# A change to a kernel

A Trainium2 kernel in raw Bass. Each change is traced through the code before it is run; then its result is given, and at the end why.

## The inputs

The reference program's inputs, by name, type and shape:

~~~text
x: float32 [2500, 256]
src: int32 [40000]
dst: int32 [40000]
edge_attr_64: float32 [40000, 64]
edge_type_8: int32 [40000]
edge_weight: float32 [40000]
L0_gnn_basis: float32 [4, 256, 256]
L0_gnn_comp: float32 [8, 4]
L0_gnn_loop_weight: float32 [256, 256]
L0_gnn_bias_param: float32 [256]
L0_ffn_router_w1: float32 [256, 128]
L0_ffn_router_b1: float32 [128]
L0_ffn_router_w2: float32 [128, 6]
L0_ffn_router_b2: float32 [6]
L0_ffn_expert_w1: float32 [6, 256, 256]
L0_ffn_expert_b1: float32 [6, 256]
L0_ffn_expert_w2: float32 [6, 256, 256]
L0_ffn_expert_b2: float32 [6, 256]
L0_ffn_expert_w3: float32 [6, 256, 256]
L0_ffn_expert_b3: float32 [6, 256]
L1_gnn_Wq: float32 [256, 256]
L1_gnn_bq: float32 [256]
L1_gnn_Wk: float32 [256, 256]
L1_gnn_bk: float32 [256]
L1_gnn_Wv: float32 [256, 256]
L1_gnn_bv: float32 [256]
L1_gnn_We: float32 [64, 32]
L1_gnn_be: float32 [32]
L1_gnn_Wo: float32 [256, 256]
L1_gnn_bo: float32 [256]
L1_gnn_ln1_g: float32 [256]
L1_gnn_ln1_b: float32 [256]
L1_gnn_ln2_g: float32 [256]
L1_gnn_ln2_b: float32 [256]
L1_gnn_W1: float32 [256, 1024]
L1_gnn_b1: float32 [1024]
L1_gnn_W2: float32 [1024, 256]
L1_gnn_b2: float32 [256]
L1_gnn_alpha: float32 [1]
L1_gnn_beta: float32 [1]
L1_ffn_router_w: float32 [8, 256]
L1_ffn_w1: float32 [8, 256, 256]
L1_ffn_b1: float32 [8, 256]
L1_ffn_w2: float32 [8, 256, 256]
L1_ffn_b2: float32 [8, 256]
~~~

## The kernel

This version passes the check below. Parts that the changes do not touch are left out, as marked.

~~~python
from contextlib import ExitStack
import concourse.bass as bass
from concourse import mybir
P = 128
N = 2500
NT = -(-N // P)
NP = NT * P
BT = 4
BLK = BT * P
NB = NP // BLK
D = 256
DK = D // P
# ... lines 13 to 72 left out
def windows(nc, engine, g, i, first=0):
    _, at = nc.values_load_multi_w_load_instructions(
        g.win[0:1, ds(i * G + first, G)], engines=[engine], min_val=0, max_val=NP,
        skip_runtime_bounds_check_because="a window starts at an edge's node, or at NP")
    return at
def ds(a, n):
    return bass.ds(a, n)
# ... lines 80 to 96 left out
def stage_load(nc, d, g):
    with ExitStack() as ctx:
# ... lines 99 to 108 left out
        with nc.Block(no_gpsimd_drain=True) as block:
            @block.sync
            def _(sp):
                sp.dma_start(ahead[:, :], d.line).then_inc(line_loaded, 16)
                for dst, src in ((g.dstI[:, :], d.dst), (g.typI[:, :], d.typ), (g.srcI[:, 0:ET], d.src), (g.ew[:, :], d.ew)):
# ... lines 114 to 150 left out
def stage_sort(nc, d, g):
    RN = 512
    with ExitStack() as ctx:
# ... lines 154 to 167 left out
        place = m.sb("place", [P, 1], I32)
# ... lines 169 to 177 left out
        with nc.Block(no_gpsimd_drain=True) as block:
            @block.gpsimd
            def _(pool):
                with pool.If(pool.value_load(g.flags[0:1, 0:1], min_val=0, max_val=1)):
# ... lines 182 to 184 left out
                    with pool.Fori(0, ET) as t:
                        pool.wait_ge(rec_ready, t + 1)
                        settle(pool)
                        nc.gpsimd.indirect_dma_start(d.sorted[:, :], bass.IndirectOffsetOnAxis(ap=place[:, 0:1], axis=0),
# ... lines 189 to 211 left out
            def _(dve):
                with dve.If(dve.value_load(g.flags[0:1, 0:1], min_val=0, max_val=1)):
# ... lines 214 to 249 left out
                    with dve.Fori(0, ET) as i:
# ... lines 251 to 258 left out
                        nc.vector.tensor_tensor(place[:, :], part[:, 0:1], rank[:, ds(i, 1)], ALU.add)
                        for c, from_ in enumerate((g.srcI, g.dstI, g.typI, g.ew)):
# ... lines 261 to 266 left out
                    with dve.Fori(0, ET) as i:
                        dve.wait_ge(back, i * 16 + 16)
                        for c, to in enumerate((g.srcI, g.dstI, g.typI, g.ew)):
# ... lines 270 to 308 left out
RINGC = 9
# ... lines 310 to 314 left out
B0 = (2,) * 10
# ... lines 316 to 318 left out
NB0 = len(B0)
READY_AFTER = [min((NG // NT + 1) * T0[b + 1], NG - 1) for b in range(NB0)]
# ... lines 321 to 333 left out
def stage_tables(nc, d, g):
    with ExitStack() as ctx:
# ... lines 336 to 380 left out
        place = {chunk: c for c, chunk in enumerate(made)}
# ... lines 382 to 390 left out
        with nc.Block(no_gpsimd_drain=True) as block:
            @block.gpsimd
            def _(pool):
# ... lines 394 to 402 left out
                nc.gpsimd.memset(g.srcI[:, ET:KS + G], 0).then_inc(shapes_ready, 1)
# ... lines 404 to 410 left out
            def _(dve):
# ... lines 412 to 443 left out
                def take(tile, j):
                    c = place[tile, j]
# ... lines 446 to 537 left out
                nc.vector.scalar_tensor_tensor(out=g.idx0[:, 0:ET], in0=g.srcI[:, 0:ET], scalar=float(NREL), in1=g.typI[:, :],
# ... lines 539 to 573 left out
                with dve.If(over):
                    with dve.Fori(0, XS) as k:
# ... lines 576 to 578 left out
                        nc.vector.tensor_copy(g.srcI[:, ds(k + ET, 1)], g.srcI[:, ds(tl, 1)]).then_inc(moved, 1)
                    dve.wait_ge(moved, XS)
            @block.scalar
            def _(act):
# ... lines 583 to 588 left out
                def take(tile, j):
                    c = place[tile, j]
# ... lines 591 to 619 left out
            def _(pe):
# ... lines 621 to 625 left out
                def chunk(tile, j):
# ... lines 627 to 629 left out
                    c = place[tile, j]
# ... lines 631 to 695 left out
def index_copies(nc, act, g, ixs, got, copied, i, slots=range(G)):
    for b in slots:
        act.wait_ge(got[b], i * 16 + 16)
        settle(act)
        nc.scalar.copy(ixs[:, b:b + 1], g.srcI[:, ds(i * G + (G + b), 1)]).then_inc(copied, 1)
def first_indices(nc, g, ixs, copied):
    for b in range(G):
        nc.scalar.copy(ixs[:, b:b + 1], g.srcI[:, b:b + 1]).then_inc(copied, 1)
def gathers(nc, pool, g, ring, ixs, table, got, copied, free, per, i):
    for b in range(G):
# ... lines 706 to 708 left out
        nc.gpsimd.indirect_dma_start(ring[:, b, :], None, table[:, :],
                                     bass.IndirectOffsetOnAxis(ap=ixs[:, b:b + 1], axis=0)).then_inc(got[b], 16)
# ... lines 711 to 717 left out
def stage_all_windows0(nc, d, g):
    with ExitStack() as ctx:
# ... lines 720 to 728 left out
        with nc.Block(no_gpsimd_drain=True) as block:
# ... lines 730 to 739 left out
            def _(pool):
                nc.gpsimd.memset(zero[:, :], 0.0).then_inc(zero_ready, 1)
                pool.wait_ge(zeroed, 32)
                with pool.Fori(0, KS) as i:
                    pool.wait_ge(copied, i + 1)
                    settle(pool)
                    nc.gpsimd.indirect_dma_start(hg[:, :], None, d.h[:, :],
                                                 bass.IndirectOffsetOnAxis(ap=ixs[:, 0:1], axis=0)).then_inc(got, 16)
# ... lines 748 to 772 left out
        m.clear()
        nc.all_engine_barrier(sem_only=True)
def gates_dve(nc, dve, g, r, t, i, n, psL, bias, last, bt=BT):
    def red(out, op):
        t.mark(nc.vector.tensor_reduce(out, r.p[:, :, 0:n], AX.X, op))
        t.wait(dve)
    def spread(v):
        return v.unsqueeze(2).to_broadcast([P, bt, n])
    if bias is None:
        t.mark(nc.vector.tensor_copy(r.p[:, :, :], psL))
    else:
        t.mark(nc.vector.tensor_tensor(r.p[:, :, :], psL, bias.unsqueeze(1).to_broadcast([P, bt, n]), ALU.add))
    t.wait(dve)
    red(r.m[:, :, 0], ALU.max)
    nc.vector.tensor_tensor(r.p[:, :, :], r.p[:, :, :], spread(r.m[:, :, 0]), ALU.subtract).then_inc(r.shifted, 1)
    dve.wait_ge(r.p_ready, last * i + 1)
    red(r.m[:, :, 0], ALU.add)
    t.mark(nc.vector.reciprocal(r.m[:, :, 1], r.m[:, :, 0]))
    t.wait(dve)
    t.mark(nc.vector.tensor_tensor(r.p[:, :, :], r.p[:, :, :], spread(r.m[:, :, 1]), ALU.mult))
    t.wait(dve)
    for j in range(2):
        red(r.m[:, :, j], ALU.max)
        t.mark(nc.vector.tensor_tensor(r.k[:, j, :, :], r.p[:, :, :], spread(r.m[:, :, j]), ALU.is_equal))
        t.wait(dve)
        t.mark(nc.vector.tensor_tensor(r.k[:, j, :, :], r.k[:, j, :, :], g.rev[:, 0:n].unsqueeze(1).to_broadcast([P, bt, n]), ALU.mult))
        t.wait(dve)
        t.mark(nc.vector.tensor_reduce(r.m[:, :, 2], r.k[:, j, :, :], AX.X, ALU.max))
        t.wait(dve)
        t.mark(nc.vector.tensor_tensor(r.k[:, j, :, :], r.k[:, j, :, :], spread(r.m[:, :, 2]), ALU.is_equal))
        t.wait(dve)
        if j == 0:
            t.mark(nc.vector.scalar_tensor_tensor(out=r.p[:, :, :], in0=r.k[:, 0, :, :], scalar=-2.0, in1=r.p[:, :, :],
                                                  op0=ALU.mult, op1=ALU.add))
            t.wait(dve)
def mix_dve(nc, dve, r, t, n, g1, g2, done, bt=BT):
    def spread(v):
        return v.unsqueeze(2).to_broadcast([P, bt, n])
    nc.vector.tensor_tensor(r.k[:, 0, :, :], r.k[:, 0, :, :], spread(g1), ALU.mult)
    t.mark(nc.vector.tensor_tensor(r.k[:, 1, :, :], r.k[:, 1, :, :], spread(g2), ALU.mult))
    t.wait(dve)
    nc.vector.tensor_tensor(r.gate[:, :, :], r.k[:, 0, :, :], r.k[:, 1, :, :], ALU.add).then_inc(done, 1)
def vec(g, name, k=0):
    c = COL[name][0] + k
    return g.cols[:, c:c + 1]
def row(g, name):
    return g.rows[:, ROW[name][0]:ROW[name][1]]
BEGIN0 = (8.50, 18.21, 26.73, 38.53, 45.39, 52.68, 59.85, 67.35, 74.08, 80.63)
PACE0 = (12.94, 10.92, 15.34, 11.02, 11.48, 10.69, 10.69, 10.36, 10.73, 11.53)
GROUP0 = {
    "PE": (("group", 0.127),),
    "DVE": (("halves", 0.124), ("prepare", 0.781),),
    "ACT": (("odd", -0.018),),
    "SP": (("store", 2.347),),
}
BLOCK0 = {
    "PE": (("turn", 0, 0.199), ("hidden", 0, 0.252), ("A", 0, 0.281), ("logits", 0, 0.297), ("A", 1, 0.304), ("B", 0, 0.338),
           ("A", 2, 0.364), ("gateT", 0, 0.365), ("B", 1, 0.372), ("A", 3, 0.382), ("bias", 0, 0.435), ("C", 0, 0.464), ("C", 1, 0.489),
           ("B", 2, 0.497), ("A", 4, 0.569), ("B", 3, 0.622), ("C", 2, 0.646), ("A", 5, 0.679), ("C", 3, 0.703), ("B", 4, 0.735),
           ("B", 5, 0.753), ("C", 4, 0.829), ("q", 2, 0.864), ("C", 5, 0.900), ("turn2", 0, 1.255), ("q", 3, 1.298), ("q", 0, 1.306),
           ("q", 1, 1.351)),
    "DVE": (("norm", 0, -0.000), ("normed", 0, 0.078), ("gates", 0, 0.303), ("C", 0, 0.509), ("C", 1, 0.583), ("C", 2, 0.654),
           ("C", 3, 0.797), ("C", 4, 0.847), ("C", 5, 0.897), ("addx", 0, 1.023), ("post", 0, 1.030), ("post1", 0, 1.066),
           ("post2", 0, 1.142), ("q", 0, 1.286), ("q", 1, 1.286), ("rest", 0, 1.341), ("q", 3, 1.344), ("low", 0, 1.492),
           ("biases", 0, 1.528), ("q", 2, 1.605)),
    "ACT": (("std", 0, 0.017), ("turn", 0, 0.211), ("hidden", 0, 0.239), ("A", 0, 0.281), ("gates", 0, 0.288), ("A", 1, 0.304),
           ("gateT", 0, 0.309), ("B", 0, 0.338), ("A", 2, 0.364), ("B", 1, 0.372), ("A", 3, 0.382), ("bias", 0, 0.424), ("B", 2, 0.497),
           ("A", 4, 0.569), ("B", 3, 0.622), ("A", 5, 0.679), ("B", 4, 0.735), ("B", 5, 0.753), ("std1", 0, 1.042), ("std2", 0, 1.095),
           ("turn2", 0, 1.287), ("high", 0, 1.327), ("mid", 0, 1.377)),
    "SP": (("kv", 0, 1.675), ("q3", 0, 1.684), ("xu", 0, 2.404)),
}
def order0(groups, engine):
    out = []
    for b in range(NB0):
        out += [(BEGIN0[b] + PACE0[b] * place, what, b, e) for what, e, place in BLOCK0[engine] if what != "q" or e < B0[b]]
    for i in range(groups):
        out += [(i + place, what, i, 0) for what, place in GROUP0[engine]]
    out.sort(key=lambda piece: piece[0])
    return [piece[1:] for piece in out]
def stage_sums_experts(nc, d, g, redo):
    with ExitStack() as ctx:
        p = "re0" if redo else "ex0"
        m = Mem(nc, ctx, p)
        if not redo:
            hg = m.sb("hg", [P, RING0, D])
            oh = m.sb("oh", [P, 3, TP, WG])
            part = m.sb("part", [WG, SUMS, D])
            odd = m.sb("odd", [WG, 2, D])
            qrow = m.sb("qrow", [P, WQ])
            dT16 = m.sb("dT16", [P, 3, P], BF16)
            rep = m.sb("rep", [P, 2, SG, H])
            dT = m.sb("dT", [P, 2, P])
            mk = m.sb("mk", [P, 4, MK], BF16)
            db = m.sb("db", [WQ, 2, TP * P], BF16)
            ohT = m.sb("ohT", [WQ, 2, TP * P], BF16)
            boB = m.sb("boB", [P, DK, P])
            ne = m.sb("ne", [P, 2, P])
        stat = m.sb("stat", [P, BT0, 6])
        mv = m.sb("mv", [P, BT0, 2])
        std = m.sb("std", [P, BT0])
        rstd = m.sb("rstd", [P, BT0])
        stat2 = m.sb("stat2", [P, BT0, 6])
        mv2 = m.sb("mv2", [P, BT0, 2])
        std2 = m.sb("std2", [P, BT0])
        rstd2 = m.sb("rstd2", [P, BT0])
        r = Names()
        r.p, r.m, r.k, r.gate, r.gateT = (m.sb("r_p", [P, BT0, E0]), m.sb("r_m", [P, BT0, 4]), m.sb("r_k", [P, 2, BT0, E0]),
                                          m.sb("gate", [P, BT0, E0]), m.sb("gateT", [E0, BLK0]))
        r.shifted, r.p_ready = m.cleared_sem("shifted"), m.cleared_sem("p_ready")
        xn = m.sb("xn", [P, BT0, D])
        xn2 = m.sb("xn2", [P, BT0, D])
        xT = m.sb("xT", [P, DK, BLK0])
        x2T = m.sb("x2T", [P, DK, BLK0])
        rhT = m.sb("rhT", [P, BLK0])
        h1 = m.sb("h1", [P, 2, DK, BLK0])
        h2 = m.sb("h2", [P, 2, DK, BLK0])
        acc = m.sb("acc", [P, BT0, D])
        qkv = m.sb("qkv", [P, BT0, 3 * D])
        q3 = m.sb("q3", [P, BT0, 3, D], BF16)
        rest = xn2
        psG = m.ps("psG", [P, 512])
        psW = m.ps("psW", [P, 2, 512])
        psH = m.ps("psH", [P, 3, 512])
        psC = m.ps("psC", [P, 2 * BT0, D])
        psD, psM = (psC[:, 2 * j:2 * j + 2, :].rearrange("p a c -> p (a c)") for j in range(2))
        turns = psW[:, 0, :].rearrange("p (k c) -> p k c", k=DK)
        mixed = psW[:, 0, :].rearrange("p (t c) -> p t c", t=BT0)
        got = [] if redo else [m.cleared_sem(f"got{b}") for b in range(RING0)]
        oh_stored, db_got, ohT_stored, mk_stored = ([] if redo else [m.cleared_sem(f"{name}{j}") for j in range(n)]
                                                    for name, n in (("oh_stored", 3), ("db_got", 2), ("ohT_stored", 2), ("mk_stored", 4)))
        names = ("oh_ready", "summed", "odd_ready", "part_ready", "stored", "joined", "filled", "qrow_ready", "grp_turned", "grp_ready", "grp_stored", "rep_ready",
                 "rep_turned", "dT_ready", "ne_ready", "cut_ready", "ohT_ready", "boB_ready", "bo_made", "ab_ready",
                 "biased", "xu_stored", "x_loaded", "sums_loaded",
                 "norm_chain", "gate_chain", "post_chain", "var_ready", "std_ready", "var2_ready", "std2_ready", "xn_ready", "xn2_ready",
                 "turned", "turned2", "xT_ready", "x2T_ready", "hidden", "rhT_ready", "logits", "gate_ready", "gate_turned", "gateT_ready",
                 "bias_mixed", "acc_ready", "acc_free", "half_made", "half_ready", "c_ready", "c_used", "qkv_made", "qkv_ready",
                 "high_ready", "rest_ready", "mid_ready", "q3_ready", "kv_stored", "q3_stored", "later")
        s = Names()
        (s.oh_ready, s.summed, s.odd_ready, s.part_ready, s.stored, s.joined, s.filled, s.qrow_ready, s.grp_turned, s.grp_ready, s.grp_stored, s.rep_ready,
         s.rep_turned, s.dT_ready, s.ne_ready, s.cut_ready, s.ohT_ready, s.boB_ready, s.bo_made, s.ab_ready,
         s.biased, s.xu_stored, s.x_loaded, s.sums_loaded,
         s.norm_chain, s.gate_chain, s.post_chain, s.var_ready, s.std_ready, s.var2_ready, s.std2_ready, s.xn_ready, s.xn2_ready,
         s.turned, s.turned2, s.xT_ready, s.x2T_ready, s.hidden, s.rhT_ready, s.logits, s.gate_ready, s.gate_turned, s.gateT_ready,
         s.bias_mixed, s.acc_ready, s.acc_free, s.half_made, s.half_ready, s.c_ready, s.c_used, s.qkv_made, s.qkv_ready,
         s.high_ready, s.rest_ready, s.mid_ready, s.q3_ready, s.kv_stored, s.q3_stored, s.later) = (m.cleared_sem(n) for n in names)
        CH = [min(P, TP * NG - c * P) for c in range(-(-TP * NG // P))]
        LAST = NB0 - 1
# ... lines 920 to 928 left out
        orders = {engine: order0(0 if redo else NG, engine) for engine in ("PE", "DVE", "ACT", "SP")}
        half = {}
        for what, b, e in orders["PE"]:
            if what in ("A", "B"):
                half[what, b, e] = len(half)
        assert [v for v in orders["PE"] if v[0] in ("A", "B")] == [v for v in orders["ACT"] if v[0] in ("A", "B")]
        before, last = {}, None
        for what, b, e in orders["PE"]:
# ... lines 937 to 947 left out
        with nc.Block(no_gpsimd_drain=True) as block:
            @block.gpsimd
            def _(pool):
                if not redo:
# ... lines 952 to 962 left out
                    for t in range(TE):
                        if t >= RING0 and t % TP == 0:
                            pool.wait_ge(s.summed, (t - RING0) // TP + 1)
                        nc.gpsimd.indirect_dma_start(hg[:, t % RING0, :], None, d.h[:, :],
                                                     bass.IndirectOffsetOnAxis(ap=g.idx0[:, t:t + 1], axis=0)).then_inc(got[t % RING0], 16)
# ... lines 968 to 973 left out
            def _(dve):
# ... lines 975 to 1038 left out
                def norm(b):
                    t = Tally(s.norm_chain, b, 3)
                    dve.wait_ge(s.sums_loaded, 16 * (NB0 if redo else b + 1))
                    if redo:
                        dve.wait_ge(s.x_loaded, 16 * NB0)
# ... lines 1044 to 1123 left out
                def program(_):
# ... lines 1125 to 1142 left out
                    for what, b, e in orders["DVE"]:
# ... lines 1144 to 1165 left out
                        if what == "biases":
# ... lines 1167 to 1234 left out
            def _(pe):
# ... lines 1236 to 1319 left out
                def program(_):
# ... lines 1321 to 1330 left out
                    for what, b, e in orders["PE"]:
# ... lines 1332 to 1368 left out
            def _(sp):
# ... lines 1370 to 1397 left out
                def program(_):
                    if redo:
                        for b in range(NB0):
# ... lines 1401 to 1403 left out
                        sp.wait_ge(s.sums_loaded, 16 * NB0)
# ... lines 1405 to 1413 left out
                    for what, b, e in orders["SP"]:
# ... lines 1415 to 1443 left out
                        if what == "xu":
# ... lines 1445 to 1453 left out
                    sp.wait_ge(s.kv_stored, 16 * NB0)
                    sp.wait_ge(s.q3_stored, 16 * NB0)
                    sp.wait_ge(s.xu_stored, 32 * NB0)
# ... lines 1457 to 1470 left out
SLOT1 = {
    "PE": (("sums", -0.271), ("feat", -0.236), ("cols", -0.027), ("turnS", 0.247), ("carry", 0.444), ("turnR", 0.580), ("ends", 0.830), ("ques", 0.900)),
    "DVE": (("carry", -0.498), ("add", -0.280), ("sub", -0.216), ("rows", -0.102), ("halves", 0.049), ("weigh", 0.145), ("max0", 0.160), ("scan", 0.184), ("max1", 0.229), ("mul", 0.311), ("back", 0.449), ("red", 0.629)),
    "ACT": (("odd", -0.123), ("exp", 0.044), ("pw", 0.245), ("feat", 0.502), ("scale", 1.507)),
    "SP": (("loadE", -0.087), ("loadQ", 0.100), ("store", 0.737), ("masks", 0.950)),
}
BLOCK1 = {
    "PE": (("att", 0, -0.093), ("wo", 0, 0.425), ("turnN", 0, 1.334), ("f", 0, 2.377), ("f", 1, 2.442), ("f", 2, 2.513), ("y", 0, 2.976),
# ... lines 1479 to 1483 left out
    "DVE": (("att", 0, -0.202), ("wo", 0, 0.407), ("norm", 0, 5.512), ("logits", 0, 6.502), ("mix", 0, 6.996), ("C", 0, 7.608),
# ... lines 1485 to 1490 left out
    "SP": (("out", 0, 14.900),),
# ... lines 1492 to 1494 left out
def order1(slots, engine):
    out = []
    for b in range(NC):
        at = start1(b, slots)
        if engine == "SP":
            out.append((at - 1, "load", b, min(max(at - 1 - LAG, 0), NG)))
        out += [(at + place, what, b, e) for what, e, place in BLOCK1[engine]]
    for i in range(slots):
        out += [(i + place, what, i, 0) for what, place in SLOT1[engine]]
    out.sort(key=lambda piece: piece[0])
    return [piece[1:] for piece in out]
def stage_attention(nc, d, g, redo):
    with ExitStack() as ctx:
        m = Mem(nc, ctx, "rea" if redo else "att")
        if not redo:
            kv = m.sb("kv", [P, RINGC * TP, 2 * D + H])
# ... lines 1511 to 1521 left out
            ends = m.sb("ends", [1, 2, H + P])
# ... lines 1523 to 1555 left out
        kv_got = [] if redo else [m.cleared_sem(f"kv_got{b}") for b in range(RINGC)]
# ... lines 1557 to 1561 left out
        names = ("filled", "q_ready", "ep_made", "ep_ready", "added", "product", "reduced", "s_ready", "turned", "scanned", "m_ready",
                 "ends_turned", "rows_chain", "rows_ready", "cols_made", "cols_ready", "first_in", "r_ready", "r_turned", "d_ready", "p_ready",
                 "fac_in", "fac_ready", "pw_ready", "pv_ready", "carried", "crow_ready", "summed", "odd_ready", "part_ready", "stored", "joined",
                 "den_chain", "att_ready", "att_turned", "aT_ready", "a_made", "u_ready", "norm_chain", "var_ready", "std_ready", "xn_ready",
                 "turned2", "xT_ready", "h_made", "h_ready", "y_made", "y_used", "x_ready", "norm3_chain", "var3_ready", "std3_ready", "xn3_ready",
                 "turned3", "x3T_ready", "logits", "gate_chain", "gate_ready", "gate_turned", "gateT_ready", "bias_mixed", "acc_ready",
                 "a1_made", "h1_ready", "c_ready", "c_used", "out_ready", "out_stored")
        s = Names()
        (s.filled, s.q_ready, s.ep_made, s.ep_ready, s.added, s.product, s.reduced, s.s_ready, s.turned, s.scanned, s.m_ready,
         s.ends_turned, s.rows_chain, s.rows_ready, s.cols_made, s.cols_ready, s.first_in, s.r_ready, s.r_turned, s.d_ready, s.p_ready,
         s.fac_in, s.fac_ready, s.pw_ready, s.pv_ready, s.carried, s.crow_ready, s.summed, s.odd_ready, s.part_ready, s.stored, s.joined,
         s.den_chain, s.att_ready, s.att_turned, s.aT_ready, s.a_made, s.u_ready, s.norm_chain, s.var_ready, s.std_ready, s.xn_ready,
         s.turned2, s.xT_ready, s.h_made, s.h_ready, s.y_made, s.y_used, s.x_ready, s.norm3_chain, s.var3_ready, s.std3_ready, s.xn3_ready,
         s.turned3, s.x3T_ready, s.logits, s.gate_chain, s.gate_ready, s.gate_turned, s.gateT_ready, s.bias_mixed, s.acc_ready,
         s.a1_made, s.h1_ready, s.c_ready, s.c_used, s.out_ready, s.out_stored) = (m.cleared_sem(n) for n in names)
        psF, psL = psT[0:1, 0:P], psT[0:1, P:2 * P]
        psCol, psCarry = psT[:, P:P + 2], psT[0:1, P + 4:P + 4 + H * VW]
        orders = {engine: order1(0 if redo else SLOTS, engine) for engine in SLOT1}
        assert redo or all(e > DONE_AFTER[b] for what, b, e in orders["SP"] if what == "load")
        bank, before, last = {}, {}, {}
        used_at, held, when = [-3, -2, -1], set(), 0
        for what, b, e in orders["PE"]:
            for unit in {"att": ("turnA",), "wo": ("wo",), "turnN": ("turnN",), "f": ("f",), "turnX": ("turnX",), "A": ("A",),
                         "logits": ("logits",), "mix": ("gateT", "bias"), "C": ("C",), "y": ("y",)}.get(what, ()):
                when += 1
                if unit == "y" and e > 0:
                    if e == FK - 1:
                        held.clear()
                        used_at[bank["y", b, 0]] = when
                    continue
                n = min((n for n in range(3) if n not in held), key=lambda n: used_at[n])
                if unit == "y":
                    held.add(n)
                used_at[n] = when
                bank[unit, b, e] = n
                before[unit, b, e] = last.get(n)
                last[n] = (unit, b, e)
        def drained(unit, b, e):
            return {"turnA": (s.aT_ready, b + 1), "wo": (s.u_ready, b + 1), "turnN": (s.xT_ready, b + 1), "f": (s.h_ready, b * FK + e + 1),
                    "y": (s.y_used, b + 1), "turnX": (s.x3T_ready, b + 1), "A": (s.h1_ready, 2 * (b * E1 + e) + 2),
                    "logits": (s.gate_chain, b * 21 + 1), "gateT": (s.gateT_ready, b + 1), "bias": (s.acc_ready, b + 1),
                    "C": (s.c_used, BC * (b * E1 + e) + BC)}[unit]
        def used(b):
            return CB - (NP - N if b == NC - 1 else 0)
        def tiles(i):
            return range(i * TP, min((i + 1) * TP, TE))
        def joins(j):
            return j - -(-j // SGG)
        def softmax(i, step):
            n = i // SGG - 1
            return n if i % SGG == step and 0 <= n < NSG else None
        with nc.Block(no_gpsimd_drain=True) as block:
            @block.gpsimd
            def _(pool):
                if not redo:
                    def join(j):
                        if j % SGG == 0:
                            return
                        at = pool.value_load(g.win[0:1, j * TP:j * TP + 1], min_val=0, max_val=NP)
                        pool.wait_ge(s.part_ready, j + 1)
                        pool.wait_ge(s.stored, 16 * j)
                        if joins(j):
                            pool.wait_ge(s.joined, 16 * joins(j))
                        nc.gpsimd.dma_start(d.o[ds(at, 1), :], part[0:1, j % 3, :], accum_op=ALU.add).then_inc(s.joined, 16)
                    for t in range(TE):
                        i = t // TP
                        if i >= RINGC and t % TP == 0:
                            pool.wait_ge(s.summed, i - RINGC + 1)
                        elif i >= 3 and t % TP == 0:
                            pool.wait_ge(s.added, i - 2)
                        nc.gpsimd.indirect_dma_start(kv[:, t % (RINGC * TP), H:H + 2 * D], None, d.kv[:, :],
                                                     bass.IndirectOffsetOnAxis(ap=g.srcI[:, t:t + 1], axis=0)).then_inc(kv_got[i % RINGC], 16)
                        if i >= RINGC and t % TP == 0:
                            join(i - RINGC)
                    for j in range(NG - RINGC, NG):
                        join(j)
                    pool.wait_ge(s.joined, 16 * joins(NG))
            @block.vector
            def _(dve):
                def heads(i):
                    return S[:, i // SGG % 2, i % SGG * TP:(i % SGG + 1) * TP, :]
                def keys(i):
                    return kv[:, i % RINGC * TP:i % RINGC * TP + TP, H:H + D]
                def add(i):
                    dve.wait_ge(kv_got[i % RINGC], 64 * (i // RINGC) + 16 * len(tiles(i)))
                    dve.wait_ge(s.ep_ready, i + 1)
                    k = keys(i).rearrange("p t (a c) -> p t a c", c=DH)
                    nc.vector.tensor_tensor(k, k, epb[:, i % 2, :, :].unsqueeze(2).to_broadcast([P, TP, H, DH]), ALU.add).then_inc(s.added, 1)
                def multiply(i):
                    dve.wait_ge(s.added, i + 1)
                    dve.wait_ge(s.q_ready, i + 1)
                    nc.vector.tensor_tensor(keys(i), keys(i), psQ[:, :, :], ALU.mult).then_inc(s.product, 1)
                def reduce(i):
                    dve.wait_ge(s.product, i + 1)
                    if i // SGG >= 2:
                        dve.wait_ge(s.d_ready, i // SGG - 1)
                    nc.vector.tensor_reduce(heads(i), keys(i).rearrange("p t (a c) -> p t a c", c=DH), AX.X, ALU.add).then_inc(s.reduced, 1)
                def scan(n):
                    dve.wait_ge(s.turned, n + 1)
                    dve.wait_ge(mk_got[n % 2], 16 * (n // 2 + 1))
                    if n >= 1:
                        dve.wait_ge(s.r_ready, n)
                    nc.vector.tensor_tensor_scan(fwd[:, :], mk[:, n % 2, 0:P], psT[:, 0:P], -FAR, ALU.add, ALU.max).then_inc(s.scanned, 1)
                def scan_back(n):
                    dve.wait_ge(s.scanned, n + 1)
                    nc.vector.tensor_tensor_scan(M[:, ::-1], mk[:, n % 2, P:0:-1], fwd[:, ::-1], -FAR, ALU.add, ALU.max).then_inc(s.m_ready, 1)
                def rows(n):
                    t = Tally(s.rows_chain, n, 3)
                    dve.wait_ge(s.ends_turned, n + 1)
                    if n == 0:
                        dve.wait_ge(s.filled, 1)
                    else:
                        dve.wait_ge(s.cols_made, n)
                        nc.vector.tensor_copy(ends[:, n % 2, 0:H], ends[:, (n + 1) % 2, P:P + H])
                    t.mark(nc.vector.tensor_copy(ends[:, n % 2, H:H + P], psL))
                    t.mark(nc.vector.tensor_tensor(fs[:, 0:P - H].rearrange("p (t a) -> p t a", a=H), psF[:, H:P].rearrange("p (t a) -> p t a", a=H),
                                                   g.cont[0:1, n * SG + 1:(n + 1) * SG].unsqueeze(2).to_broadcast([1, SG - 1, H]), ALU.add))
                    t.wait(dve)
                    t.mark(nc.vector.tensor_tensor(lc[:, :, :], ends[:, n % 2, 0:P].rearrange("p (t a) -> p t a", a=H),
                                                   g.cont[0:1, n * SG:(n + 1) * SG].unsqueeze(2).to_broadcast([1, SG, H]), ALU.add))
                    nc.vector.tensor_tensor(lnew[:, :], ends[:, n % 2, H:H + P], fs[:, :], ALU.max)
                    t.wait(dve)
                    nc.vector.tensor_tensor(fnew[:, :], psF, lc[:, :, :].rearrange("p t a -> p (t a)"), ALU.max).then_inc(s.rows_ready, 1)
                    t.close()
                def factor(n):
                    dve.wait_ge(s.rows_ready, n + 1)
                    if n >= 2:
                        dve.wait_ge(s.crow_ready, n - 2)
                    nc.vector.tensor_tensor(fac[:, n % 2, :], lc[:, 0, :], fnew[:, 0:H], ALU.subtract).then_inc(s.fac_in, 1)
                def columns(n):
                    dve.wait_ge(s.cols_made, n + 1)
                    nc.vector.tensor_copy(col[:, :], psCol).then_inc(s.cols_ready, 1)
                def maximum(n, part_of):
                    if part_of == 0:
                        dve.wait_ge(s.cols_ready, n + 1)
                        if n >= 1:
                            dve.wait_ge(s.r_turned, n)
                        nc.vector.scalar_tensor_tensor(out=R[:, :], in0=mk[:, n % 2, HEAD:HEAD + P], scalar=col[:, 0:1], in1=M[:, :],
                                                       op0=ALU.add, op1=ALU.max).then_inc(s.first_in, 1)
                    else:
                        dve.wait_ge(s.first_in, n + 1)
                        nc.vector.scalar_tensor_tensor(out=R[:, :], in0=mk[:, n % 2, TAIL:TAIL + P], scalar=col[:, 1:2], in1=R[:, :],
                                                       op0=ALU.add, op1=ALU.max).then_inc(s.r_ready, 1)
# ... lines 1705 to 1719 left out
                def weigh(i):
                    n = i // SGG
                    dve.wait_ge(s.p_ready, n + 1)
                    b = i % RINGC * TP
# ... lines 1724 to 1823 left out
                def program(_):
                    if not redo:
                        nc.vector.memset(ends[:, :, :], -FAR)
# ... lines 1827 to 1829 left out
                    for what, b, e in orders["DVE"]:
# ... lines 1831 to 1897 left out
            def _(act):
                def features(i):
                    act.wait_ge(s.ep_made, i + 1)
                    if i >= 2:
                        act.wait_ge(s.added, i - 1)
                    nc.scalar.copy(epb[:, i % 2, :, :].rearrange("p (a t) c -> p t a c", a=2),
                                   psE[:, 0:P].rearrange("p (t a c) -> p t a c", a=2, c=DH)).then_inc(s.ep_ready, 1)
# ... lines 1905 to 1913 left out
                def program(_):
                    if not redo:
                        features(0)
                    for what, b, e in orders["ACT"]:
# ... lines 1918 to 1924 left out
                        if what == "pw":
                            i, j = b, b - LAG
                            if 0 <= j + 1 < NG:
                                n = j + 1
                                b = n % RINGC * TP
# ... lines 1930 to 1943 left out
                        if what == "feat":
                            i, j = b, b - LAG
                            if i + 1 < NG:
                                features(i + 1)
# ... lines 1948 to 1953 left out
                            act.wait_ge(s.turned2, b + 1)
                            for k in range(DK):
                                ins = nc.scalar.activation(t1[:, k, :], psR[:, bank["turnN", b, 0], k * CB:(k + 1) * CB], ACT.Identity,
                                                           bias=vec(g, "ln2_b", k), scale=vec(g, "ln2_g", k))
                            ins.then_inc(s.xT_ready, 1)
                        if what == "f":
                            act.wait_ge(s.h_made, b * FK + e + 1)
                            nc.scalar.activation(h[:, e % 4, 0:used(b)], psR[:, bank["f", b, e], 0:used(b)], ACT.Gelu, bias=vec(g, "gb1", e)).then_inc(s.h_ready, 1)
                        if what == "norm":
                            root(std3, mv3, s.var3_ready, s.std3_ready, b)
                        if what == "turnX":
                            act.wait_ge(s.turned3, b + 1)
                            nc.scalar.copy(t3[:, :, :].rearrange("p k c -> p (k c)"), psR[:, bank["turnX", b, 0], :]).then_inc(s.x3T_ready, 1)
                        if what == "A":
                            n = b * E1 + e
                            act.wait_ge(s.a1_made, n + 1)
                            for k in range(DK):
                                nc.scalar.activation(h1[:, n % 3, k, 0:used(b)], psR[:, bank["A", b, e], k * CB:k * CB + used(b)], ACT.Gelu,
                                                     bias=vec(g, "mb1", 2 * e + k)).then_inc(s.h1_ready, 1)
                        if what == "logits":
                            act.wait_ge(r.shifted, b + 1)
                            nc.scalar.activation(r.p[:, :, :], r.p[:, :, :], ACT.Exp).then_inc(r.p_ready, 1)
                        if what == "mix":
                            act.wait_ge(s.gate_turned, b + 1)
                            nc.scalar.copy(r.gateT[:, :], psR[0:E1, bank["gateT", b, 0], 0:CB]).then_inc(s.gateT_ready, 1)
                program(act)
            @block.tensor
            def _(pe):
                def queries(i):
                    pe.wait_ge(in_got[i % INS], 32 * (i // INS + 1))
                    if i >= 1:
                        pe.wait_ge(s.product, i)
                    for t in range(TP):
                        ins = nc.tensor.matmul(psQ[:, t, :], ohT[:, i % INS, t * P:(t + 1) * P], qw[:, i % INS, :], start=True, stop=True)
                    ins.then_inc(s.q_ready, 1)
                def features(i):
                    pe.wait_ge(eft_got[i % INS], 32 * (i // INS + 1))
                    if i >= 1:
                        pe.wait_ge(s.ep_ready, i)
                    for c in range(TP // 2):
                        ins = nc.tensor.matmul(psE[:, c * 2 * DH:(c + 1) * 2 * DH], eft[:, i % INS, c * P:(c + 1) * P], g.we[:, :],
                                               start=True, stop=True)
                    ins.then_inc(s.ep_made, 1)
                def sums(i):
                    pe.wait_ge(oh_got[i % 3], 16 * (i // 3 + 1))
                    pe.wait_ge(s.pv_ready, i + 1)
                    pe.wait_ge(s.pw_ready, i + 1)
                    if i >= 1:
                        pe.wait_ge(s.part_ready, i)
                    carries = i >= 1 and i % SGG == 0
                    second = i * TP + 1
                    for t in (i * TP, second, i * TP + 3, i * TP + 2) if carries else tiles(i):
                        at = t % 2 * (P // 2)
                        if carries and t == i * TP + 2:
                            pe.wait_ge(s.crow_ready, i // SGG)
                            nc.tensor.matmul(psG[0:1, 0:H * VW], g.ident[0:1, 0:1], crow[:, :, :].rearrange("p a c -> p (a c)"), start=False, stop=False)
                        ins = nc.tensor.matmul(psG[at:at + WG, 0:H * VW], oh[:, i % 3, t % TP, :], kv[:, t % (RINGC * TP), 0:H * VW],
                                               start=(t <= second), stop=(t >= tiles(i)[-1] - 1))
                    ins.then_inc(s.summed, 1)
                def take(unit, b, e):
                    if before[unit, b, e]:
                        pe.wait_ge(*drained(*before[unit, b, e]))
                    return psR[:, bank[unit, b, e], :]
                def turned(out, v):
                    for k in range(DK):
                        for q in range(BC):
                            ins = nc.tensor.transpose(out[:, k * CB + q * P:k * CB + (q + 1) * P], v[:, q, k * P:(k + 1) * P], g.ident[:, :])
                    return ins
                def program(_):
                    if not redo:
                        pe.wait_ge(g.loaded1, 16 * N_LOADED1)
                        queries(0)
                        features(0)
                    for what, b, e in orders["PE"]:
                        if what == "turnS":
                            i, j = b, b - LAG
                            if (n := softmax(i, 0)) is not None:
                                pe.wait_ge(s.s_ready, min(NG, (n + 1) * SGG))
                                if n >= 1:
                                    pe.wait_ge(s.d_ready, n)
                                if n >= 2:
                                    pe.wait_ge(s.crow_ready, n - 1)
                                nc.tensor.transpose(psT[:, 0:P], S[:, n % 2, :, :].rearrange("p t a -> p (t a)"), g.ident[:, :]).then_inc(s.turned, 1)
                        if what == "sums":
                            i, j = b, b - LAG
                            if 0 <= j < NG:
                                sums(j)
                        if what == "cols":
                            i, j = b, b - LAG
                            if (n := softmax(i, 1)) is not None:
                                pe.wait_ge(s.rows_ready, n + 1)
                                nc.tensor.matmul(psCol[:, 0:1], fnew[:, :], g.ident[0:1, 0:1], start=True, stop=True)
                                nc.tensor.matmul(psCol[:, 1:2], lnew[:, :], g.ident[0:1, 0:1], start=True, stop=True).then_inc(s.cols_made, 1)
                        if what == "ques":
                            i, j = b, b - LAG
                            if i + 1 < NG:
                                queries(i + 1)
                        if what == "feat":
                            i, j = b, b - LAG
                            if i + 1 < NG:
                                features(i + 1)
                        if what == "ends":
                            i, j = b, b - LAG
                            if (n := softmax(i, 0)) is not None:
                                pe.wait_ge(s.m_ready, n + 1)
                                nc.tensor.transpose(psF, M[:, 0:1], g.ident[:, :])
                                nc.tensor.transpose(psL, M[:, P - 1:P], g.ident[:, :]).then_inc(s.ends_turned, 1)
                        if what == "turnR":
                            i, j = b, b - LAG
                            if (n := softmax(i, 1)) is not None:
                                pe.wait_ge(s.r_ready, n + 1)
                                nc.tensor.transpose(psT[:, 0:P], R[:, :], g.ident[:, :]).then_inc(s.r_turned, 1)
                        if what == "carry":
                            i, j = b, b - LAG
                            if 0 < j + 1 < NG and (j + 1) % SGG == 0:
                                n = (j + 1) // SGG
                                pe.wait_ge(s.part_ready, j + 1)
                                pe.wait_ge(s.d_ready, n + 1)
                                nc.tensor.matmul(psCarry, g.follow[0:WG, j:j + 1], part[:, j % 3, :], start=True, stop=True).then_inc(s.carried, 1)
                        if what == "att":
                            out = take("turnA", b, e)
                            pe.wait_ge(s.att_ready, b + 1)
                            turned(out, n1).then_inc(s.att_turned, 1)
                        if what == "wo":
                            out = take("wo", b, e)
                            pe.wait_ge(s.aT_ready, b + 1)
                            for q in range(BC):
                                for k in range(DK):
                                    ins = nc.tensor.matmul(out[:, q * D:(q + 1) * D], t1[:, k, q * P:(q + 1) * P], g.wo[:, k, :], start=(k == 0), stop=(k == DK - 1))
                            ins.then_inc(s.a_made, 1)
                        if what == "turnN":
                            out = take("turnN", b, e)
                            pe.wait_ge(s.xn_ready, b + 1)
                            turned(out, n1).then_inc(s.turned2, 1)
                        if what == "f":
                            out = take("f", b, e)
                            if b == 0 and e == 0:
                                pe.wait_ge(g.f_loaded, 32 * FK)
                            if e == 0:
                                pe.wait_ge(s.xT_ready, b + 1)
                            for k in range(DK):
                                ins = nc.tensor.matmul(out[:, 0:used(b)], g.f1[:, k, e * P:(e + 1) * P], t1[:, k, 0:used(b)], start=(k == 0), stop=(k == DK - 1))
                            ins.then_inc(s.h_made, 1)
# ... lines 2097 to 2150 left out
            def _(sp):
# ... lines 2152 to 2157 left out
                def load_features(i, features):
                    if i >= INS:
                        sp.wait_ge(s.ep_made, i - INS + 1)
                    for a in range(2):
                        sp.dma_start(eft[a * ED:(a + 1) * ED, i % INS, :],
                                     features[:, (2 * i + a) * (TP // 2 * P):(2 * i + a + 1) * (TP // 2 * P)]).then_inc(eft_got[i % INS], 16)
# ... lines 2164 to 2183 left out
                def steps(features):
                    if not redo:
                        load_features(0, features)
                        load_queries(0)
                        load_features(1, features)
# ... lines 2189 to 2193 left out
                    for what, b, e in orders["SP"]:
# ... lines 2195 to 2211 left out
                        if what == "loadE" and b + INS < NG:
                            load_features(b + INS, features)
# ... lines 2214 to 2238 left out
def stage_all_windows1(nc, d, g):
    with ExitStack() as ctx:
# ... lines 2241 to 2250 left out
        with nc.Block(no_gpsimd_drain=True) as block:
            @block.scalar
            def _(act):
                nc.scalar.copy(ixs[:, :], g.srcI[:, 0:1]).then_inc(copied, 1)
                with act.Fori(0, KS) as i:
# ... lines 2256 to 2259 left out
                    nc.scalar.copy(ixs[:, :], g.srcI[:, ds(i + 1, 1)]).then_inc(copied, 1)
            @block.gpsimd
            def _(pool):
                nc.gpsimd.memset(zero[:, :], 0.0).then_inc(zero_ready, 1)
                pool.wait_ge(zeroed, 32)
                with pool.Fori(0, KS) as i:
                    pool.wait_ge(copied, i + 1)
                    settle(pool)
                    nc.gpsimd.indirect_dma_start(kv[:, :], None, d.kv[:, :],
                                                 bass.IndirectOffsetOnAxis(ap=ixs[:, 0:1], axis=0)).then_inc(got, 16)
# ... lines 2270 to 2303 left out
def stage_scores(nc, d, g):
    with ExitStack() as ctx:
# ... lines 2306 to 2325 left out
        with nc.Block(no_gpsimd_drain=True) as block:
# ... lines 2327 to 2345 left out
            def _(sp):
                def body(i, extra, features):
                    at = windows(nc, mybir.EngineType.SP, g, i)
                    for h in range(2):
                        sp.wait_ge(s.ep_made, i * 2 + (h + 1))
                        settle(sp)
                        if not extra:
                            sp.dma_start(eft[0:ED, h, :], features[:, ds((i * G + 4 * h) * P, 4 * P)]).then_inc(eft_got[h], 64)
                        for j in range(4):
                            b = 4 * h + j
                            if extra:
                                tl = sp.value_load(g.tile[0:1, ds(i * G + b, 1)], min_val=0, max_val=ET - 1)
                                sp.dma_start(eft[0:ED, h, j * P:(j + 1) * P], features[:, ds(tl * P, P)]).then_inc(eft_got[h], 16)
# ... lines 2359 to 2362 left out
                def steps(features):
                    with sp.Fori(0, ET // G) as i:
                        body(i, False, features)
                    over = sp.value_load(g.over[0:1, 0:1], min_val=0, max_val=2 * NP)
                    with sp.If(over):
                        with sp.Fori(ET // G, KS // G) as i:
                            body(i, True, features)
# ... lines 2370 to 2593 left out
def program(nc):
# ... lines 2595 to 2612 left out
    with ExitStack() as ctx:
# ... lines 2614 to 2624 left out
        g.srcI = m.sb("srcI", [P, KS + G], I32)
# ... lines 2626 to 2692 left out
def layout(i):
    import numpy as np
    def cat(names, shape):
        return np.concatenate([np.asarray(i[n]).reshape(shape) for n in names], axis=1)
# ... lines 2697 to 2707 left out
    out["line"] = np.ascontiguousarray(np.concatenate([line[:EP].reshape(P, LINE), line[LINE:][::LINE].reshape(P, 1)], axis=1))
# ... lines 2709 to 2714 left out
    out["rows"] = np.concatenate([cat(row[n], (1, -1)) for n in ROWS], axis=1)
# ... lines 2716 to 2730 left out
~~~

## The check

Each version is built for the chip and then run in the instruction-level simulator with its race detector on. The run must end, and the outputs must be finite and agree with the reference within bounds. A version can fail by a data race, a semaphore race, a deadlock, NaN or inf, wrong values, a read of memory that it has not written, or a refusal by the build. The simulator fills memory that was never written with NaN and refuses most reads of bytes that still belong to an earlier tile. The race detector takes semaphore waits and drains, with what follows from them, as order. Queue order serves between TensorE's matmuls and transposes, except in the row-tile case below; on another engine it does not order a compute instruction's write after an earlier compute instruction's read, whatever the distance. It also counts as data races, when nothing orders them, two engines on one PSUM bank and 32-partition quadrant, reads included; two matmuls from different row tiles of one tiling mode into one bank and quadrant; and two Pool instructions in which different Q7 cores both read or both write the same 16 partitions, the cores being counted from each operand's start partition. A wait on an engine's compute instruction covers its earlier compute instructions. Most reads of SBUF or PSUM bytes last written under another tensor's name are refused, padding included.

## Change 1, to the kernel above

~~~diff
--- before.py
+++ after.py
@@ -1630,7 +1630,7 @@
                         elif i >= 3 and t % TP == 0:
                             pool.wait_ge(s.added, i - 2)
                         nc.gpsimd.indirect_dma_start(kv[:, t % (RINGC * TP), H:H + 2 * D], None, d.kv[:, :],
-                                                     bass.IndirectOffsetOnAxis(ap=g.srcI[:, t:t + 1], axis=0)).then_inc(kv_got[i % RINGC], 16)
+                                                     bass.IndirectOffsetOnAxis(ap=g.srcI[:, t:t + 1], axis=0), compute_op=ALU.add).then_inc(kv_got[i % RINGC], 16)
                         if i >= RINGC and t % TP == 0:
                             join(i - RINGC)
                     for j in range(NG - RINGC, NG):
~~~

### Trace

1. The diff has one hunk, in `stage_attention`, Pool program, `if not redo`. The indirect gather from `d.kv` into `kv[:, t % (RINGC * TP), H:H + 2 * D]` gains `compute_op=ALU.add`. Buffer touched: the SBUF ring `kv`, shape `[P, RINGC * TP, 2 * D + H]`. Semaphores `kv_got[i % RINGC]`, index `g.srcI[:, t:t + 1]`, increments of 16 and all waits keep their form.

2. What the operand does. The gather so far replaced 2*D = 512 columns of a slot with the rows of `d.kv` named by `g.srcI`. With an add, the DMA reads its destination, adds the gathered row and writes the sum. The Trainium skill's DMA page says that an accumulate reads its destination and writes it later. So the destination becomes a read operand, and its earlier contents enter the result.

3. Legality. The instruction issues from `nc.gpsimd`, and the skill's DMA page gives per-element accumulate to the software path, GpSimd only. The same file accumulates from Pool in `join` with `accum_op=ALU.add` on a plain `dma_start`. Here the keyword is `compute_op`, on `indirect_dma_start`. Whether that name is accepted with an SBUF destination and an indirect source is not settled by a printed line; the skill names indirect accumulate-add for a scatter. A refusal remains possible, though no printed line shows it.

4. First trips: who writes the slot before the add reads it? t = 0: i = 0, slot 0, columns H to H+512. The guards `if i >= RINGC` and `elif i >= 3` are both false, so nothing is waited on. The DMA reads `kv[:, 0, H:H+512]`.
   The tensor is made by `kv = m.sb("kv", [P, RINGC * TP, 2 * D + H])` inside this stage's own `ExitStack`. Is there a memset of `kv`? The printed start of the DVE program is `nc.vector.memset(ends[:, :, :], -FAR)`, with lines 1827 to 1829 left out; Pool begins at `def join(j)` and the loop with nothing between. Even a DVE memset of `kv` in the hidden lines would need a Pool wait before t = 0, and no wait is printed there.
   An initialisation before the Block (lines 1511 to 1561) is not visible, but the replacing gather would have had no use for one on these columns. The `exp`/`pw` steps of a group come after its gathers.

5. What that read returns. SBUF under the name `kv` has not been written at this point; the bytes are either NaN fill or bytes last written under another tensor's name, as earlier stages use the same space. The check refuses both kinds of read. So t = 0 meets a refused read, if the simulator treats the accumulate's destination as a read, which its semantics require. Should the read pass unrefused, NaN or stale values would be added.

6. A middle trip, i = RINGC = 9, t = 36 if TP = 4 (`keys` and `64 * (i // RINGC)` with 16 per tile agree with TP = 4). Slot 36 % 36 = 0. The wait is `pool.wait_ge(s.summed, 1)`, after group 0's matmuls. By then `add` and `multiply` have overwritten the key columns in place (`keys(i)` gets the sum, then the product), and `weigh` changes the slot too, on hidden lines. The new gather adds fresh keys to what the slot then holds: even with a zeroed ring, the second turn gives wrong finite keys.
   The last trip, t = TE - 1, adds in the same way to what group i - 9 left. So a zero start would not save it.

7. Ordering. Does the extra read race? At t = 36 `s.summed` covers PE's reads; DVE writes to the slot precede `s.pw_ready` and `s.pv_ready` in the chain that `sums` waits on, and `s.summed` follows. The read falls under the same order as the write it accompanies, so no new race opens on reuse. For i = 3 to 8 the wait is `s.added >= i - 2`, on slots not yet used. Within one DMA each partition's destination is distinct, so repeated source indices do no harm.

8. Semaphores and hangs: the count stays 16 per gather, so `add` still reaches `64 * (i // RINGC) + 16 * len(tiles(i))`. This closes the suspicion of a deadlock.

9. Weighing. Certain on every schedule is the read of an unwritten ring at t = 0, before any value reaches an output. Behind it come NaN if the read is let through, then wrong values from the ring's second turn. A build refusal of the combination is the other outcome that could come sooner, but rests on no printed rule. The forecast is a refused read of memory that `kv` never wrote.

Verdict before the run: it reads memory that it has not written, or goes out of bounds (chance of passing: 2 in 100).

### Result

The version read memory that it had not written, or went out of bounds.

~~~text
RuntimeError: Attempt to read data for sbuf tensor att_kv (id: 168) accessed memory that's potentially conflicting with
  - e0_u (line 84, 
~~~

## Trying a fix

Steps 4 and 5 found this: `att_kv` (id: 168) is the never-written `kv`, read by the accumulate, and `e0_u` (line 84, where the message is cut) names the bytes' earlier owner. Each gather needs zeroed columns, on every ring turn (step 6), with a completion wait.

~~~diff
--- before.py
+++ after.py
@@ -1555,4 +1555,5 @@
         psR = m.ps("psR", [P, 3, 512])
         kv_got = [] if redo else [m.cleared_sem(f"kv_got{b}") for b in range(RINGC)]
+        kv_zeroed = None if redo else m.cleared_sem("kv_zeroed")
         in_got = [m.cleared_sem(f"in_got{b}") for b in range(INS)]
         eft_got = [m.cleared_sem(f"eft_got{b}") for b in range(INS)]
@@ -1630,4 +1631,8 @@
                         elif i >= 3 and t % TP == 0:
                             pool.wait_ge(s.added, i - 2)
+                        if t % TP == 0:
+                            slot = t % (RINGC * TP)
+                            nc.gpsimd.memset(kv[:, slot:slot + len(tiles(i)), H:H + 2 * D], 0.0).then_inc(kv_zeroed, 1)
+                            pool.wait_ge(kv_zeroed, i + 1)
                         nc.gpsimd.indirect_dma_start(kv[:, t % (RINGC * TP), H:H + 2 * D], None, d.kv[:, :],
                                                      bass.IndirectOffsetOnAxis(ap=g.srcI[:, t:t + 1], axis=0), compute_op=ALU.add).then_inc(kv_got[i % RINGC], 16)
~~~

Every group's destination is zeroed after the `s.summed` wait that already guards slot reuse, and `kv_zeroed` at `i + 1` puts the memset before the group's gathers. Adding to zero then restores the replaced values on all ring turns. All memsets start at partition 0, so the Q7 cores keep their partitions. The remaining risks are one more semaphore in an unprinted total and how the accumulating gather is modelled. Chance of passing: 85 in 100.

The patched version passed the check.

The run confirms that zeroing each group's columns, with a wait on `kv_zeroed`, lets the accumulating gathers pass; it was not run on a chip. The patch cures the fault and keeps the add. Its price is a memset, and a wait for it on Pool, before each group's gathers. The forecast's "Every group's destination is zeroed after the `s.summed` wait" is false for i below 9: that wait begins at `i >= RINGC`.

## Why change 1 failed

The deciding rule is from the Trainium skill's DMA page: an accumulate reads its destination and writes it later. Before the change the ring was just as uninitialised; the plain overwrite protected it, because the old bytes never entered the result.

A chip would be harmed too (not run): leftovers would be added to the first rows, and later rows to what their slots held before.

The trace in hindsight. Steps 2, 4 and 5 decided it. Step 5 left open NaN fill or another tensor's bytes; the message points to the latter. Step 3's doubt about a build refusal is settled: the version was built and ran as far as this read. What step 6 says of `weigh`, step 4 of the `exp`/`pw` steps, and step 7 of the DVE writes that precede `s.pw_ready` and `s.pv_ready`, rests on left-out lines; the reuse fault itself follows from the printed loop, and no run showed it alone. The patched version zeroes each group's columns on every turn, so it has neither fault. Steps 7 and 8, no new race and no deadlock, could not be tested by the first run, which stopped early; the patched version, with its added memset and wait, showed neither.

To carry over. When a DMA changes from a copy to an accumulate, check who writes its destination before the first trip, and, where the bytes are reused, what they hold when their turn comes round again.
